# Reordering the closing steps: last chunk's head sum and second norm ahead of the previous chunk's routing, across PE, ACT, DVE and Pool

A Trainium2 kernel in raw Bass, reviewed for correctness before it was run.

## The reference

~~~python
import numpy as np
import jax
import jax.numpy as jnp
def _softmax(x, axis=-1):
    return jax.nn.softmax(x, axis=axis)
def _gelu(x):
    return jax.nn.gelu(x, approximate=True)
def _silu(x):
    return jax.nn.silu(x)
def _sigmoid(x):
    return jax.nn.sigmoid(x)
def _layernorm(x, axis=-1, eps=1e-05):
    m = jnp.mean(x, axis=axis, keepdims=True)
    v = jnp.var(x, axis=axis, keepdims=True)
    return (x - m) / jnp.sqrt(v + eps)
def _scatter_add(tgt, idx, src, axis=0):
    return tgt.at[idx].add(src)
def _segment_sum(src, seg, n):
    return jax.ops.segment_sum(src, seg, n)
kernel_name = 'mk_adaln_d1_jaxref_r8_ac5a52'
def setup_inputs(seed: int=0):
    np.random.seed(seed)
    _w = jnp.asarray
    def _L0_attn_setup():
        import jax, jax.numpy as jnp
        import numpy as np
        import math
        DIM = 128
        H = 16
        D = 64
        M = 64
        B = 1
        N = 256
        def _orf_omega(key):
            blocks = []
            n_blocks = (M + D - 1) // D
            for i in range(n_blocks):
                G = jax.random.normal(jax.random.fold_in(key, i), (D, D), dtype=jnp.float32)
                Q, _ = jnp.linalg.qr(G)
                blocks.append(Q.T)
            return jnp.concatenate(blocks, axis=0)[:M]
        def _phi(x, omega):
            proj = jnp.einsum('bhnd,md->bhnm', x, omega)
            norm = 0.5 * jnp.sum(x * x, axis=-1, keepdims=True)
            return jnp.exp(proj - norm) / math.sqrt(M)
        def _heads(t):
            b, n, _ = t.shape
            return t.reshape(b, n, H, D).transpose(0, 2, 1, 3)
        key = jax.random.key(seed)
        ks = jax.random.split(key, 7)
        inner = H * D
        x = jax.random.normal(ks[0], (B, N, DIM), dtype=jnp.float32)
        omega = _orf_omega(ks[1])
        wq = jax.random.normal(ks[2], (inner, DIM), dtype=jnp.float32) * 0.02
        wk = jax.random.normal(ks[3], (inner, DIM), dtype=jnp.float32) * 0.02
        wv = jax.random.normal(ks[4], (inner, DIM), dtype=jnp.float32) * 0.02
        wo = jax.random.normal(ks[5], (DIM, inner), dtype=jnp.float32) * 0.02
        bo = jnp.zeros((DIM,), dtype=jnp.float32)
        return {'x': x, 'omega': omega, 'wq': wq, 'wk': wk, 'wv': wv, 'wo': wo, 'bo': bo}
    _L0_attn_in = _L0_attn_setup()
    def _L0_ffn_setup():
        import math
        import jax, jax.numpy as jnp
        import numpy as np
        K = 2
        CAP_FACTOR = 1.0
        EPS = 1e-09
        key = jax.random.key(seed)
        ks = jax.random.split(key, 6)
        B, S, D, H, E = (4, 256, 128, 512, 8)
        x = jax.random.normal(ks[0], (B, S, D), jnp.float32)
        wg = jax.random.normal(ks[1], (D, E), jnp.float32) * 0.02
        w1 = jax.random.normal(ks[2], (E, D, H), jnp.float32) * 0.02
        b1 = jnp.zeros((E, H), jnp.float32)
        w2 = jax.random.normal(ks[3], (E, H, D), jnp.float32) * 0.02
        b2 = jnp.zeros((E, D), jnp.float32)
        return {'x': x, 'wg': wg, 'w1': w1, 'b1': b1, 'w2': w2, 'b2': b2}
    _L0_ffn_in = _L0_ffn_setup()
    _L0_c = _w((lambda *s: np.random.randn(*s).astype(np.float32) * 0.05)(4, 128))
    _L0_wmod = _w((lambda *s: np.random.randn(*s).astype(np.float32) * 0.05)(128, 6 * 128) * 128 ** (-0.5))
    _d = {'L0_attn_x': _L0_attn_in['x'], 'L0_attn_omega': _L0_attn_in['omega'], 'L0_attn_wq': _L0_attn_in['wq'], 'L0_attn_wk': _L0_attn_in['wk'], 'L0_attn_wv': _L0_attn_in['wv'], 'L0_attn_wo': _L0_attn_in['wo'], 'L0_attn_bo': _L0_attn_in['bo'], 'L0_ffn_wg': _L0_ffn_in['wg'], 'L0_ffn_w1': _L0_ffn_in['w1'], 'L0_ffn_b1': _L0_ffn_in['b1'], 'L0_ffn_w2': _L0_ffn_in['w2'], 'L0_ffn_b2': _L0_ffn_in['b2'], 'L0_c': _L0_c, 'L0_wmod': _L0_wmod}
    _x0 = _d['L0_attn_x']
    _d['L0_attn_x'] = jax.random.normal(jax.random.fold_in(jax.random.key(seed), 1), (4, 1024, 128), dtype=_x0.dtype)
    del _x0
    return _d
def reference(L0_attn_x, L0_attn_omega, L0_attn_wq, L0_attn_wk, L0_attn_wv, L0_attn_wo, L0_attn_bo, L0_ffn_wg, L0_ffn_w1, L0_ffn_b1, L0_ffn_w2, L0_ffn_b2, L0_c, L0_wmod):
    def _L0_attn_ref(x, omega, wq, wk, wv, wo, bo):
        import jax, jax.numpy as jnp
        import numpy as np
        import math
        DIM = 128
        H = 16
        D = 64
        M = 64
        B = 1
        N = 256
        def _orf_omega(key):
            blocks = []
            n_blocks = (M + D - 1) // D
            for i in range(n_blocks):
                G = jax.random.normal(jax.random.fold_in(key, i), (D, D), dtype=jnp.float32)
                Q, _ = jnp.linalg.qr(G)
                blocks.append(Q.T)
            return jnp.concatenate(blocks, axis=0)[:M]
        def _phi(x, omega):
            proj = jnp.einsum('bhnd,md->bhnm', x, omega)
            norm = 0.5 * jnp.sum(x * x, axis=-1, keepdims=True)
            return jnp.exp(proj - norm) / math.sqrt(M)
        def _heads(t):
            b, n, _ = t.shape
            return t.reshape(b, n, H, D).transpose(0, 2, 1, 3)
        b, n, _ = x.shape
        q = _heads(x @ wq.T)
        k = _heads(x @ wk.T)
        v = _heads(x @ wv.T)
        phi_q = _phi(q, omega)
        phi_k = _phi(k, omega)
        kv = jnp.einsum('bhnm,bhnd->bhnmd', phi_k, v)
        kv_cumsum = jnp.cumsum(kv, axis=2)
        k_cumsum = jnp.cumsum(phi_k, axis=2)
        out = jnp.einsum('bhnm,bhnmd->bhnd', phi_q, kv_cumsum)
        z = 1.0 / (jnp.einsum('bhnm,bhnm->bhn', phi_q, k_cumsum) + 1e-06)
        out = out * z[..., None]
        out = out.transpose(0, 2, 1, 3).reshape(b, n, H * D)
        return out @ wo.T + bo
    def _L0_ffn_ref(x, wg, w1, b1, w2, b2):
        import math
        import jax, jax.numpy as jnp
        import numpy as np
        K = 2
        CAP_FACTOR = 1.0
        EPS = 1e-09
        B, S, D = x.shape
        E = wg.shape[1]
        xt = x.reshape(-1, D)
        N = xt.shape[0]
        cap = int(math.ceil(CAP_FACTOR * K * N / E))
        logits = xt.astype(jnp.float32) @ wg.astype(jnp.float32)
        scores = jax.nn.softmax(logits, axis=-1)
        gvals, gidx = jax.lax.top_k(scores, K)
        gvals = gvals / jnp.clip(gvals.sum(-1, keepdims=True), EPS)
        offset = jnp.zeros((E,), jnp.int32)
        pos_l, keep_l = ([], [])
        for kk in range(K):
            m = jax.nn.one_hot(gidx[:, kk], E, dtype=jnp.int32)
            loc = jnp.cumsum(m, axis=0) - 1 + offset[None, :]
            offset = offset + m.sum(axis=0)
            pos = jnp.take_along_axis(loc, gidx[:, kk:kk + 1], axis=1)[:, 0]
            keep = pos < cap
            pos_l.append(jnp.where(keep, pos, 0))
            keep_l.append(keep)
        pos = jnp.stack(pos_l, axis=1)
        keep = jnp.stack(keep_l, axis=1)
        gvals = gvals * keep
        e_flat = gidx.reshape(-1)
        p_flat = pos.reshape(-1)
        kmask = keep.reshape(-1).astype(x.dtype)
        x_rep = jnp.repeat(xt, K, axis=0)
        disp = jnp.zeros((E, cap, D), x.dtype).at[e_flat, p_flat].add(x_rep * kmask[:, None])
        h = jax.nn.gelu(jnp.einsum('ecd,edh->ech', disp, w1) + b1[:, None, :], approximate=False)
        y = jnp.einsum('ech,ehd->ecd', h, w2) + b2[:, None, :]
        yk = y[e_flat, p_flat]
        w = gvals.reshape(-1).astype(x.dtype)
        out = (yk * w[:, None]).reshape(N, K, D).sum(axis=1)
        return out.reshape(B, S, D)
    x = L0_attn_x
    mod = (_silu(L0_c) @ L0_wmod).reshape(L0_c.shape[0], 6, 1, -1)
    sa, ca, ga, sb, cb, gb = (mod[:, 0], mod[:, 1], mod[:, 2], mod[:, 3], mod[:, 4], mod[:, 5])
    ga = (2 * (ga >= 0) - 1) * jnp.maximum(jnp.abs(ga), 0.25)
    gb = (2 * (gb >= 0) - 1) * jnp.maximum(jnp.abs(gb), 0.25)
    h = _layernorm(x, axis=-1) * (1 + ca) + sa
    x = x + ga * _L0_attn_ref(h, L0_attn_omega, L0_attn_wq, L0_attn_wk, L0_attn_wv, L0_attn_wo, L0_attn_bo)
    h = _layernorm(x, axis=-1) * (1 + cb) + sb
    x = x + gb * _L0_ffn_ref(h, L0_ffn_wg, L0_ffn_w1, L0_ffn_b1, L0_ffn_w2, L0_ffn_b2)
    return x
_drawn_inputs = setup_inputs
def setup_inputs(seed=0):
    import zlib
    import numpy as np
    out = dict(_drawn_inputs(seed))
    spreads = {'L0_attn_bo': (0.0, 0.32), 'L0_ffn_b1': (0.0, 0.8), 'L0_ffn_b2': (0.0, 0.465)}
    factors = {'L0_attn_omega': 8.0,
     'L0_attn_wq': 8.0,
     'L0_attn_wk': 8.0,
     'L0_attn_wv': 8.0,
     'L0_attn_wo': 8.0,
     'L0_ffn_wg': 3.209,
     'L0_ffn_w1': 6.043,
     'L0_ffn_w2': 5.489}
    for name, (base, spread) in spreads.items():
        noise = np.random.default_rng([zlib.crc32(name.encode()), seed]).standard_normal(out[name].shape)
        drawn = base * np.exp(spread * noise) if base else spread * noise
        out[name] = jnp.asarray(drawn.astype(out[name].dtype))
    for name, factor in factors.items():
        out[name] = (out[name] * factor).astype(out[name].dtype)
    return out
~~~

## The kernel before

This version passed the check below.

Parts that the change does not touch are left out, as marked.

~~~python
from contextlib import ExitStack
import concourse.bass as bass
from concourse import mybir
F32 = mybir.dt.float32
F32R = mybir.dt.float32r
BF16 = mybir.dt.bfloat16
I32 = mybir.dt.int32
U32 = mybir.dt.uint32
ALU = mybir.AluOpType
ACT = mybir.ActivationFunctionType
AX = mybir.AxisListType.X
P = 128
def build(nc, x, omega, wq, wk, wv, wo, bo, wg, w1, b1, w2, b2, cond, wmod, out):
    B, S, D = x.shape
    M, DH = omega.shape
    HD = wq.shape[0]
    H = HD // DH
    NP = H // 2
    E, _, HID = w1.shape
    KH = HID // P
    N = B * S
    NCH = N // P
    CPB = S // P
    CAP = (2 * N + E - 1) // E
    NSL = E * CAP // P
    TPE = CAP // P
    GS = 4
    NG = NSL // GS
    RW = D + 3
    BLANK = 8
    VW = DH + 1
    HALF = P // 2
    SKIP = 200000
    FEATURE_SCALE = float(M) ** -0.5
    assert D == P and DH == 64 and M == 64 and E == 8 and CAP % (GS * P) == 0 and HD == 1024
    dispatched = nc.dram_tensor("dispatched", [2 * E * CAP, RW], F32, kind="Internal").ap()
    y_rows = nc.dram_tensor("y_rows", [2 * N, D], F32, kind="Internal").ap()
    with ExitStack() as ctx:
        def sb(name, shape, dt=F32):
            return ctx.enter_context(nc.sbuf_tensor(name, shape, dt))
        sems = {}
        def sem(name):
            if name not in sems:
                sems[name] = ctx.enter_context(nc.semaphore(name))
# ... lines 45 to 80 left out
        psum = [ctx.enter_context(nc.psum_tensor(f"bank{i}", [P, 512], F32)) for i in range(8)]
# ... lines 82 to 90 left out
        def moments(dve, tag, src, st, mv, var, n):
# ... lines 92 to 95 left out
            dve.tensor_scalar(var[:], mv[:, 1:2], 1e-5, None, ALU.add).then_inc(sem(tag + "_var"), 1)
        def rstd(pool, tag, var, rs, n):
            pool.wait_ge(sem(tag + "_var"), n)
            pool.tensor_tensor(rs[:], var[:], power[:], ALU.pow).then_inc(sem(tag + "_rstd"), 1)
# ... lines 100 to 102 left out
        def first_norm(dve, n, par):
            dve.wait_ge(sem("hT_in"), times(n - 1))
            dve.wait_ge(sem("ln1_rstd"), n + 1)
            dve.tensor_scalar(xn[par][:], x_sb[:, bass.ds(n * D, D)], mv1[:, 0:1], rs1[:, 0:1],
                              ALU.subtract, ALU.mult).then_inc(sem("xn_ready"), 1)
        def by_pairs(w, half):
            return w[:].rearrange("p (z t m) -> p t z m", z=2, m=M)[:, half * 4:half * 4 + 4]
        def attention():
            with ExitStack() as tmp:
                def tsb(name, shape, dt=F32):
                    return tmp.enter_context(nc.sbuf_tensor(name, shape, dt))
# ... lines 114 to 165 left out
                WEIGHTS = [(k, half) for k in ("q", "pq", "k", "v", "pk") for half in range(2)]
                SPLIT = {k: 2 * i for i, k in enumerate(("q", "pq", "k", "v", "pk"))}
                MODS = (ga_b, sb_b, cb_b, gb_b)
                MOD_BANK = (6, 6, 2, 3)
                X_PIECES = ((0, 1), (1, 2), (3, 9), (12, 10), (22, 10))
# ... lines 171 to 177 left out
                TURNS = {0: ["q0", "k0", "v0", "pq0", "pk0"], 1: ["q1", "k1", "v1", "pq1", "pk1"],
# ... lines 179 to 181 left out
                BANK = {k: b for b, ks in TURNS.items() for k in ks}
                BEFORE = {k: ks[i - 1] for ks in TURNS.values() for i, k in enumerate(ks)}
# ... lines 184 to 196 left out
                with nc.Block(no_gpsimd_drain=True) as block:
                    @block.tensor
                    def _(pe):
# ... lines 200 to 244 left out
                        def attend_state(g, c, par, j):
                            if g == 0:
                                if c >= 2:
                                    pe.wait_ge(sem("lg_out"), c - 1)
                            else:
                                for z in range(2):
# ... lines 251 to 393 left out
                        def keep_busy(n):
                            for i in range(n):
                                pe.transpose(psum[0][:, 0:P], ident[:], ident[:])
                        def routing_T(c, par):
                            if c <= NCH:
                                pe.wait_ge(sem("o2_out"), c)
                            pe.wait_ge(sem("h2_ready"), c - 1)
                            pe.transpose(psum[BANK["h2T"]][:, 0:P], h2_cur[par][:, 0:D], ident[:]).then_inc(sem("h2T_in"), 1)
                        def routing_logits(c):
                            pe.wait_ge(sem("h2T_out"), c - 1)
                            pe.matmul(psum[BANK["lg"]][:, 0:E], h2T[:], wg_sb[:], start=True, stop=True).then_inc(sem("lg_in"), 1)
                        def routing_rank(c):
                            o = psum[BANK["rank"]]
                            if c < NCH:
                                pe.wait_ge(sem("gain1_out"), c + 1)
                            pe.wait_ge(sem("hot_ready"), c - 1)
                            pe.matmul(o[:, 0:2 * E], tri[:], hot[:], start=True, stop=True)
                            pe.matmul(o[:, 2 * E:4 * E], ones[:], hot[:], start=True, stop=True).then_inc(sem("rank_in"), 1)
                        def add_heads(c):
                            pe.wait_ge(sem("attT0_out"), c)
                            pe.wait_ge(sem("attT1_out"), c)
                            if c < NCH:
                                pe.wait_ge(sem("gain1_out"), c + 1)
                            for t in range(NP):
                                mm = pe.matmul(psum[BANK["wo"]][:, 0:D], attT[:, t, :], woT[:, t, :], start=(t == 0), stop=(t == NP - 1))
                            mm.then_inc(sem("wo_in"), 1)
                        def closing_steps():
                            c, par = NCH, NCH % 2
                            attend_state(1, c - 1, 1 - par, CPB - 1)
                            keep_busy(6)
                            attend(1, c - 1, 1 - par, CPB - 1)
                            keep_busy(12)
                            attended_T(0, c)
                            routing_T(c, par)
                            attended_T(1, c)
                            routing_logits(c)
                            keep_busy(4)
                            add_heads(c)
                            routing_rank(c)
                            c, par = NCH + 1, 1 - par
                            keep_busy(24)
                            routing_T(c, par)
                            keep_busy(2)
                            routing_logits(c)
                            keep_busy(8)
                            routing_rank(c)
                            keep_busy(48)
                        def step(c, b, j):
                            if isinstance(c, int) and c >= NCH:
                                if c == NCH:
                                    closing_steps()
                                return
                            par = j % 2
                            nxt = 1 - par
                            front, back, tail = live(c, 1), live(c), live(c, -1)
                            last = live(c, -2)
                            if front:
                                pe.wait_ge(sem("h_split"), c + 2)
# ... lines 452 to 469 left out
                            if front:
                                project("v0", c, nxt)
                                project("v1", c, nxt)
                            if last:
                                routing_T(c, par)
                            if front:
                                project("pq0", c, nxt)
                                project("pq1", c, nxt)
                            if last:
                                routing_logits(c)
                            if live(c, 2):
                                pe.wait_ge(sem("gain0_out"), c + 1)
                                pe.wait_ge(sem("xn_ready"), c + 3)
                                pe.transpose(psum[BANK["hT"]][:, 0:P], xn[par][:], ident[:]).then_inc(sem("hT_in"), 1)
                            if tail:
                                attended_T(0, c)
# ... lines 486 to 502 left out
                    def _(act):
# ... lines 504 to 517 left out
                        def shift_scale(c, b, j, par):
                            act.wait_ge(sem("hT_in"), c + 3)
                            act.wait_ge(sem("h_split"), c + 2)
                            own = bass.ds(b + (j + 2) // CPB, 1)
                            rows = psum[7 if c < 0 else BANK["hT"]][:, 0:P].unsqueeze(1).to_broadcast([P, 2, P])
                            act.activation(h_full[:], rows, ACT.Identity, bias=sa_col[:, own], scale=ca_col[:, own])
                            act.activation(h_hi[par][:], rows, ACT.Identity, bias=sa_col[:, own],
                                           scale=ca_col[:, own]).then_inc(sem("hT_out"), 1)
                        def values(c, nxt):
                            for half in range(2):
                                act.wait_ge(sem(f"v{half}_in"), c + 2)
                                act.copy(v_sb[nxt][:, half * 8:half * 8 + 8, 0:DH],
                                         psum[half][:].rearrange("p (h d) -> p h d", d=DH)).then_inc(sem(f"v{half}_out"), 1)
                        def weight_hi(n):
                            k, half = WEIGHTS[n]
                            act.wait_ge(sem("wT_filled"), n + 1)
                            act.copy(by_pairs(wT_hi[k], half), weight_bank(n)[:].rearrange("p (t z m) -> p t z m", z=2, m=M)).then_inc(sem("wT_hi_done"), 1)
                        def modulation_out(m):
                            act.wait_ge(sem("mod_filled"), m + 2)
                            if MODS[m] is cb_b:
                                act.activation(MODS[m][:, 0:B * D], psum[MOD_BANK[m]][:], ACT.Copy, bias=1.0).then_inc(sem("mod_used"), 1)
                            else:
                                act.copy(MODS[m][:, 0:B * D], psum[MOD_BANK[m]][:]).then_inc(sem("mod_used"), 1)
                        def opening():
                            act.dma_start(c_nat[:], cond).then_inc(sem("s_c"), 16)
# ... lines 543 to 566 left out
                            exps("k", -1, 0)
                            modulation_out(1)
                            modulation_out(2)
                            modulation_out(3)
                            for half in range(2):
                                act.wait_ge(sem("woT_filled"), half + 1)
                                act.copy(woT[:, half * 4:half * 4 + 4, :].rearrange("p j d -> p (j d)"), psum[4 + half][:]).then_inc(sem("woT_ready"), 1)
                        def step(c, b, j):
                            par = j % 2
                            nxt = 1 - par
                            front, back, tail = live(c, 1), live(c), live(c, -1)
                            def features_T_out(k, half):
                                act.wait_ge(sem(f"t{k}{half}_in"), c + 1)
                                act.activation(phiT[k][par if k == "q" else 0][:, half * 4:half * 4 + 4, :].rearrange("p a b -> p (a b)"),
                                               psum[BANK[f"t{k}{half}"]][:], ACT.Copy, scale=FEATURE_SCALE).then_inc(sem(f"t{k}{half}_out"), 1)
                            last = live(c, -2)
                            if front:
                                squares("q", c)
                            if back:
                                features_T_out("q", 0)
                                features_T_out("k", 0)
                            if front:
                                squares("k", c)
                            if back:
                                features_T_out("q", 1)
                                features_T_out("k", 1)
                            if front:
                                values(c, nxt)
                            if last:
                                act.wait_ge(sem("h2T_in"), c - 1)
                                act.copy(h2T[:], psum[BANK["h2T"]][:, 0:P]).then_inc(sem("h2T_out"), 1)
                                act.wait_ge(sem("lg_in"), c - 1)
                                act.copy(lg_now[:], psum[BANK["lg"]][:, 0:E]).then_inc(sem("lg_out"), 1)
                            if live(c, 2):
                                shift_scale(c, b, j, par)
                            if tail:
                                for half in range(2):
                                    act.wait_ge(sem(f"attT{half}_in"), c)
                                    act.copy(attT[:, half * 4:half * 4 + 4, :].rearrange("p a b -> p (a b)"),
                                             psum[BANK[f"attT{half}"]][:]).then_inc(sem(f"attT{half}_out"), 1)
                            if front:
                                exps("q", c, nxt)
                            if last:
                                act.wait_ge(sem("choose_step"), 4 * (c - 1) - 1)
                                act.wait_ge(sem("weight_step"), times(4 * (c - 2)))
                                act.activation(prob[:], below[:], ACT.Exp, accum_out=total[:]).then_inc(sem("prob_ready"), 1)
                                if c == NCH + 1:
                                    act.activation(gelu_begun[:], power[:], ACT.Gelu)
                            if front:
                                exps("k", c, nxt)
                        opening()
                        on_steps(act, step)
                    @block.vector
                    def _(dve):
                        def sum_squares(k, c):
                            dve.wait_ge(sem(f"{k}1_out"), c + 2)
# ... lines 623 to 633 left out
                        def weight_lo(n):
                            k, half = WEIGHTS[n]
                            dve.wait_ge(sem("wT_hi_done"), n + 1)
                            dve.tensor_tensor(by_pairs(wT_lo[k], half), weight_bank(n)[:].rearrange("p (t z m) -> p t z m", z=2, m=M),
                                              by_pairs(wT_hi[k], half).bitcast(F32), ALU.subtract).then_inc(sem("wT_split"), 1)
                        def condition(n):
                            if n == 0:
# ... lines 641 to 705 left out
                        def step(c, b, j):
# ... lines 707 to 730 left out
                            def state_add(g):
                                dve.wait_ge(sem(f"gain{g}_in"), c + 1)
                                pairs = slice(4 * g, 4 * g + 4)
                                early, late = (psum[BANK[k]][:, 0:4 * VW].rearrange("p (a w) -> p a w", w=VW)
                                               for k in (f"early{g}", f"late{g}"))
                                done = sem("mid_ready") if j < CPB - 1 else sem(f"gain{g}_out")
# ... lines 737 to 741 left out
                                if j < CPB - 1:
                                    dve.wait_ge(sem("mid_ready"), 2 * gains(b, j) + g + 1)
                                    dve.scalar_tensor_tensor(out=state[nxt][:, pairs, :], in0=late, scalar=FEATURE_SCALE,
                                                             in1=mid[:, pairs, :], op0=ALU.mult, op1=ALU.add)\
                                       .then_inc(sem(f"gain{g}_out"), 1)
                            def choose():
                                n = c - 1
                                dve.wait_ge(sem(f"sent{par}"), times(32 * ((c - 2) >> 1)))
                                dve.wait_ge(sem("lg_out"), n)
                                dve.max(top[:], lg_now[:]).then_inc(sem("choose_step"), 1)
                                dve.wait_ge(sem("choose_step"), 4 * n - 3)
                                dve.max_index(best[:], top[:], lg_now[:]).then_inc(sem("choose_step"), 1)
                                dve.tensor_scalar(below[:], top[:], top[:, 0:1], None, ALU.subtract).then_inc(sem("choose_step"), 1)
                                dve.wait_ge(sem("choose_step"), 4 * n - 2)
                                dve.tensor_copy(best_f[:], best[:, 0:2]).then_inc(sem("choose_step"), 1)
                                dve.wait_ge(sem("choose_step"), 4 * n)
                                dve.tensor_scalar(hot[:, 0:E], iota_e[:], best_f[:, 0:1], None, ALU.is_equal)
                                dve.tensor_scalar(hot[:, E:2 * E], iota_e[:], best_f[:, 1:2], -1.0, ALU.is_equal, ALU.mult)\
                                   .then_inc(sem("hot_ready"), 1)
                            def find_places():
                                n = c - 1
                                dve.wait_ge(sem("rank_in"), n)
                                dve.tensor_tensor(place[:], psum[BANK["rank"]][:, 0:2 * E], taken[:], ALU.add).then_inc(sem("slot_step"), 1)
                                dve.tensor_tensor(taken[:], psum[BANK["rank"]][:, 2 * E:4 * E], taken[:], ALU.add).then_inc(sem("rank_out"), 1)
                            def find_slots():
                                n = c - 1
                                dve.wait_ge(sem("slot_step"), 5 * n - 4)
# ... lines 769 to 772 left out
                                                         op0=ALU.mult, op1=ALU.add).then_inc(sem("slot_step"), 1)
                                dve.wait_ge(sem("slot_step"), 5 * n - 2)
                                dve.tensor_tensor(place[:], place[:], hot[:], ALU.mult).then_inc(sem("slot_step"), 1)
                                dve.wait_ge(sem("slot_step"), 5 * n - 1)
                                dve.tensor_reduce(slot_f[:], place[:].rearrange("p (k e) -> p k e", e=E), AX, ALU.add).then_inc(sem("slot_step"), 1)
                                dve.wait_ge(sem("slot_step"), 5 * n)
                                dve.tensor_tensor(slot[par][:], slot_f[:], sign[:], ALU.mult).then_inc(sem("slot_ready"), 1)
                            def last_norm(c):
                                n, own = c - 1, slice((B - 1) * D, B * D)
                                dve.wait_ge(sem("wo_out"), c)
                                dve.tensor_tensor(upd[1][:], upd[0][:], ga_b[:, own], ALU.mult).then_inc(sem("norm2_step"), 1)
                                dve.wait_ge(sem("norm2_step"), 3 * c - 2)
                                dve.tensor_tensor(x2_now[:], x_sb[:, n * D:c * D], upd[1][:], ALU.add).then_inc(sem("x2_ready"), 1)
                                dve.wait_ge(sem("x2_ready"), c)
                                moments(dve, "ln2", x2_now[:], st2, mv2, var2, c)
                                dve.wait_ge(sem("ln2_rstd"), c)
                                dve.tensor_scalar(xn2[:], x2_now[:], mv2[:, 0:1], rs2[:, 0:1], ALU.subtract, ALU.mult).then_inc(sem("norm2_step"), 1)
                                dve.wait_ge(sem("norm2_step"), 3 * c - 1)
                                dve.tensor_tensor(xm2[:], xn2[:], cb_b[:, own], ALU.mult).then_inc(sem("norm2_step"), 1)
                                dve.wait_ge(sem("norm2_step"), 3 * c)
                                dve.wait_ge(sem(f"sent{nxt}"), 32 * (n >> 1))
                                dve.wait_ge(sem("h2T_in"), c - 2)
                                dve.tensor_tensor(h2_cur[nxt][:, 0:D], xm2[:], sb_b[:, own], ALU.add).then_inc(sem("h2_ready"), 1)
                                dve.wait_ge(sem("w1_in0"), 16)
                                dve.tensor_copy(w1_hi[0], w1_nat[0][:]).then_inc(sem("w1_hi_done"), 1)
                                dve.wait_ge(sem("w1_hi_done"), 1)
                                dve.tensor_tensor(w1_lo[0], w1_nat[0][:], w1_hi[0].bitcast(F32), ALU.subtract).then_inc(sem("w1_split"), 1)
                            last = live(c, -2)
                            if isinstance(c, int) and c == 0:
                                dve.wait_ge(sem("later_loads"), 16 * 6)
                            if c < 2:
                                bound_gate(c)
                            if front:
                                sum_squares("q", c)
                            if live(c, 3):
                                first_moments(dve, c + 3)
                            if front:
                                sum_squares("k", c)
                            if tail:
                                normalise(1, c - 1)
                            if back:
                                state_add(0)
                                mask(0)
                                mask(1)
                            if front:
                                exponent("q", 0, c)
                                exponent("q", 1, c)
                            if live(c, 3):
                                first_norm(dve, c + 3, nxt)
                            if last:
                                choose()
                            if back:
                                state_add(1)
                            if front:
                                exponent("k", 0, c)
                            if last:
                                find_places()
                            if front:
                                exponent("k", 1, c)
                            if back:
                                normalise(0, c)
                            if last and c >= NCH:
                                find_slots()
                            if tail:
                                dve.wait_ge(sem("x2_ready"), times(c - 1))
                                dve.wait_ge(sem("wo_in"), c)
                                dve.tensor_tensor(upd[0][:], psum[BANK["wo"]][:, 0:D], bo_b[:], ALU.add).then_inc(sem("wo_out"), 1)
                            if last and c < NCH:
                                find_slots()
                            if c == NCH:
                                last_norm(c)
                            elif tail:
                                dve.wait_ge(sem("x2_ready"), c)
                                moments(dve, "ln2", x2_now[:], st2, mv2, var2, c)
                        opening()
                        on_steps(dve, step)
                    @block.gpsimd
                    def _(pool):
                        def low(n):
                            pool.wait_ge(sem("hT_out"), n + 1)
                            pool.tensor_tensor(h_lo[n % 2][:], twice(h_full)[:, 0:P + HALF], twice(h_hi[n % 2])[:, 0:P + HALF].bitcast(F32), ALU.subtract).then_inc(sem("h_split"), 1)
                        def opening():
                            pool.memset(om_blk[:], 0.0).then_inc(sem("ident_ready"), 1)
                            pool.memset(ident[:], 0.0).then_inc(sem("p_chain"), 1)
                            pool.memset(causal[:], 1.0).then_inc(sem("p_chain"), 1)
                            pool.wait_ge(sem("p_chain"), 2)
                            pool.affine_select(out=ident[:], in_=ident[:], compare_op=ALU.not_equal, fill=1.0, base=0,
# ... lines 860 to 871 left out
                            def iota(t, step, base, mult=0):
                                pool.iota(t, pattern=[[step, t.shape[1]]], base=base, channel_multiplier=mult,
                                               allow_small_or_imprecise_dtypes=True).then_inc(sem("tables"), 1)
                            iota(token[:], 1, 0, NCH)
                            pool.iota(slot_number[:].rearrange("p (g t) -> p g t", t=GS), pattern=[[GS * P, NG], [1, GS]], base=0,
                                      channel_multiplier=GS, allow_small_or_imprecise_dtypes=True).then_inc(sem("tables"), 1)
# ... lines 878 to 885 left out
                            pool.wait_ge(sem("tables"), 12)
                            rstd(pool, "ln1", var1, rs1, 1)
                            for i in range(2):
                                pool.memset(v_sb[i][:, :, DH:VW], 1.0).then_inc(sem("p_chain"), 1)
                            pool.wait_ge(sem("p_chain"), 6)
                            low(0)
                            rstd(pool, "ln1", var1, rs1, 2)
                            low(1)
                            rstd(pool, "ln1", var1, rs1, 3)
                        def step(c, b, j):
                            par = j % 2
                            nxt = 1 - par
                            last = live(c, -2)
                            def find_weights():
                                n = c - 1
# ... lines 901 to 905 left out
                                pool.wait_ge(sem("weight_step"), 4 * n - 2)
                                pool.tensor_tensor(both[:], both[:], inverse[:], ALU.pow).then_inc(sem("weight_step"), 1)
                                pool.wait_ge(sem("weight_step"), 4 * n - 1)
                                pool.tensor_scalar(h2_cur[par][:, D + 1:D + 3], prob[:, 0:2], both[:, 0:1], None, ALU.mult).then_inc(sem("weight_step"), 1)
                            def scatter():
                                pool.wait_ge(sem("weight_step"), 4 * (c - 1))
                                pool.wait_ge(sem("slot_ready"), c - 1)
                                for k in range(2):
                                    pool.indirect_dma_start(
                                        out=dispatched[:, :], in_=h2_cur[par][:], in_offset=None,
                                        out_offset=bass.IndirectOffsetOnAxis(ap=slot[par][:, k:k + 1].bitcast(U32), axis=0),
                                        bounds_check=2 * E * CAP - 1, oob_is_err=False).then_inc(sem(f"sent{par}"), 16)
                            if isinstance(c, int) and c == NCH:
                                pool.wait_ge(sem(f"sent{nxt}"), 32 * ((c - 1) >> 1))
                                pool.tensor_copy(h2_cur[nxt][:, D:D + 1], token[:, c - 1:c])
                                find_weights()
                                rstd(pool, "ln2", var2, rs2, c)
                                scatter()
                                pool.wait_ge(sem("x2_ready"), c)
                                pool.tensor_copy(x_sb[:, (c - 1) * D:c * D], x2_now[:])
                                return
                            if live(c, 3):
                                rstd(pool, "ln1", var1, rs1, c + 4)
                            if live(c, 2):
                                low(c + 2)
                            if last:
                                find_weights()
                            if live(c, -1):
                                n = c - 1
                                own = bass.ds((b + (j - 1) // CPB) * D, D)
                                xs = x_sb[:, bass.ds(n * D, D)]
                                pool.wait_ge(sem("wo_out"), c)
                                pool.tensor_tensor(upd[1][:], upd[0][:], ga_b[:, own], ALU.mult).then_inc(sem("norm2_step"), 1)
                                pool.wait_ge(sem("norm2_step"), 3 * c - 2)
                                pool.tensor_tensor(x2_now[:], xs, upd[1][:], ALU.add).then_inc(sem("x2_ready"), 1)
                                rstd(pool, "ln2", var2, rs2, c)
                                pool.wait_ge(sem("x2_ready"), c)
                                pool.tensor_copy(xs, x2_now[:])
                                pool.wait_ge(sem("ln2_rstd"), c)
                                pool.tensor_scalar(xn2[:], x2_now[:], mv2[:, 0:1], rs2[:, 0:1], ALU.subtract, ALU.mult).then_inc(sem("norm2_step"), 1)
                                pool.wait_ge(sem("norm2_step"), 3 * c - 1)
                                pool.tensor_tensor(xm2[:], xn2[:], cb_b[:, own], ALU.mult).then_inc(sem("norm2_step"), 1)
                                pool.wait_ge(sem("norm2_step"), 3 * c)
                                pool.wait_ge(sem(f"sent{nxt}"), times(32 * (n >> 1)))
                                pool.wait_ge(sem("h2T_in"), times(c - 2))
                                pool.tensor_copy(h2_cur[nxt][:, D:D + 1], token[:, bass.ds(n, 1)])
                                pool.tensor_tensor(h2_cur[nxt][:, 0:D], xm2[:], sb_b[:, own], ALU.add).then_inc(sem("h2_ready"), 1)
                            if last:
                                scatter()
                            if isinstance(c, int) and c == 1:
                                for i in range(2):
                                    pool.wait_ge(sem(f"blanked{i}"), 16 * (E * CAP // (P * BLANK)))
                        opening()
                        on_steps(pool, step)
                        for par in range(2):
                            pool.wait_ge(sem(f"sent{par}"), 16 * NCH)
                    @block.sync
                    def _(sp):
# ... lines 964 to 985 left out
                        for e in range(2):
                            sp.dma_start(w1_nat[e][:], w1_rows[e * P:(e + 1) * P, :]).then_inc(sem(f"w1_in{e}"), 16)
                            sp.dma_start(w2_sb[e][:], w2_rows[:, e * KH:(e + 1) * KH, :]).then_inc(sem(f"w2_in{e}"), 16)
                        for i in range(2 * N // (P * BLANK)):
# ... lines 990 to 996 left out
        def experts():
            with ExitStack() as tmp:
                def tsb(name, shape, dt=F32):
                    return tmp.enter_context(nc.sbuf_tensor(name, shape, dt))
                GW = GS * P
                HC = CPB // 2
                NPASS = NCH // HC
# ... lines 1004 to 1018 left out
                GPE = TPE // GS
                BODY = 2 * GPE
                WARM = 40
                BETWEEN = 12
                FIRST = GS // 2
                CLOSING = 158
                BY_PE = (3, 5, 7)
# ... lines 1026 to 1031 left out
                LAST_BANKS = (7, 0, 1, 6)
# ... lines 1033 to 1039 left out
                with nc.Block(no_gpsimd_drain=True) as block:
                    @block.sync
                    def _(sp):
                        def step(g, j, w, e):
# ... lines 1044 to 1054 left out
                            if j % GPE == 0 and at_least(e, 1) and exists(e + 1):
                                sp.wait_ge(sem("w1_split"), e)
                                sp.dma_start(w1_nat[1 - w][:], w1_rows[bass.ds((e + 1) * P, P), :]).then_inc(sem(f"w1_in{1 - w}"), 16)
                        on_groups(sp, step)
                        for par in range(2):
# ... lines 1060 to 1083 left out
                    def _(pe):
# ... lines 1085 to 1100 left out
                        def step(g, j, w, e):
# ... lines 1102 to 1117 left out
                            pe.wait_ge(sem("rowsT_split"), g + 1)
                            pe.wait_ge(sem("w1_split"), e + 1)
                            for k in range(KH):
                                pe.wait_ge(sem(f"hid{k}_out"), g)
                                o, ks = psum[2 + k][:], slice(k * P, (k + 1) * P)
                                pe.matmul(o, w1_hi[w][:, ks], rowsT_hi[par][:], start=True, stop=False)
                                pe.matmul(o, w1_lo[w][:, ks], rowsT_hi[par][:], start=False, stop=False)
                                pe.matmul(o, w1_hi[w][:, ks], rowsT_lo[par][:], start=False, stop=True).then_inc(sem(f"hid{k}_in"), 1)
                        for i in range(WARM):
                            pe.transpose(psum[5][:, 0:P], ident[:], ident[:])
# ... lines 1128 to 1138 left out
                    def _(act):
                        for part in range(2):
                            first_rows(act, 1, part)
                        def step(g, j, w, e):
                            par = j % 2
                            act.wait_ge(sem("rowsT_in"), g + 1)
                            act.wait_ge(sem("hid3_in"), times(g - 1))
                            act.copy(rowsT_hi[par][:], psum[par][:]).then_inc(sem("rowsT_hi_done"), 1)
                            act.wait_ge(sem("y_in"), times(g - 1))
                            for k in range(KH):
# ... lines 1149 to 1160 left out
                    def _(dve):
                        def split_w1(e, w, g):
                            dve.wait_ge(sem(f"w1_in{w}"), ((e >> 1) + 1) * 16)
                            dve.wait_ge(sem("hid3_in"), times(g))
                            dve.tensor_copy(w1_hi[w], w1_nat[w][:]).then_inc(sem("w1_hi_done"), 1)
                            dve.wait_ge(sem("w1_hi_done"), e + 1)
                            dve.tensor_tensor(w1_lo[w], w1_nat[w][:], w1_hi[w].bitcast(F32), ALU.subtract).then_inc(sem("w1_split"), 1)
                        def merge_tile(g, t, par):
                            return dve.scalar_tensor_tensor(out=rows[par][:, t, :], in0=region[1][par][:, t, :],
# ... lines 1170 to 1212 left out
                        def step(g, j, w, e):
                            par = j % 2
                            dve.wait_ge(sem("rowsT_hi_done"), g + 1)
                            dve.tensor_tensor(rowsT_lo[par][:], psum[par][:], rowsT_hi[par][:].bitcast(F32), ALU.subtract).then_inc(sem("rowsT_split"), 1)
                            if j % GPE == 1 and exists(e + 1):
                                split_w1(e + 1, 1 - w, g - 1)
# ... lines 1219 to 1250 left out
_INS = ["L0_attn_x", "L0_attn_omega", "L0_attn_wq", "L0_attn_wk", "L0_attn_wv", "L0_attn_wo", "L0_attn_bo",
        "L0_ffn_wg", "L0_ffn_w1", "L0_ffn_b1", "L0_ffn_w2", "L0_ffn_b2", "L0_c", "L0_wmod"]
_OUTS = [((4, 1024, 128), "float32")]
def kernel(**inputs):
# ... lines 1255 to 1260 left out
    for name in _INS:
        a = _np.ascontiguousarray(inputs[name])
        arrays[f"in_{name}_dram"] = a
        args.append(nc.dram_tensor(f"in_{name}_dram", a.shape, _mybir.dt.from_np(a.dtype), kind="ExternalInput").ap())
    for i, (shape, dtype) in enumerate(_OUTS):
        dt = _mybir.dt.from_np(_np.dtype(dtype))
        args.append(nc.dram_tensor(f"out_{i}_dram", shape, dt, kind="ExternalOutput").ap())
# ... lines 1268 to 1272 left out
~~~

## The change

At the closing step c = NCH, the last chunk's attention projection and second layer norm form the critical chain, while routing of the chunk before it has slack. The change lets the tensor engine run both attended transposes and `add_heads` first, and moves the routing transpose and logits behind them, with the scalar engine's copies in the same order. On the vector engine `choose` now fills the wait for the reciprocal deviation inside `last_norm`, and `find_places` and `find_slots` follow the new rows. Pool computes the deviation before the gate weights, and the first expert's weight split moves to step NCH + 1.

~~~diff
--- before.py
+++ after.py
@@ -423,13 +423,13 @@
                             keep_busy(6)
                             attend(1, c - 1, 1 - par, CPB - 1)
                             keep_busy(12)
                             attended_T(0, c)
-                            routing_T(c, par)
                             attended_T(1, c)
-                            routing_logits(c)
                             keep_busy(4)
                             add_heads(c)
+                            routing_T(c, par)
+                            routing_logits(c)
                             routing_rank(c)
                             c, par = NCH + 1, 1 - par
                             keep_busy(24)
                             routing_T(c, par)
@@ -578,8 +578,13 @@
                             def features_T_out(k, half):
                                 act.wait_ge(sem(f"t{k}{half}_in"), c + 1)
                                 act.activation(phiT[k][par if k == "q" else 0][:, half * 4:half * 4 + 4, :].rearrange("p a b -> p (a b)"),
                                                psum[BANK[f"t{k}{half}"]][:], ACT.Copy, scale=FEATURE_SCALE).then_inc(sem(f"t{k}{half}_out"), 1)
+                            def logits_out():
+                                act.wait_ge(sem("h2T_in"), c - 1)
+                                act.copy(h2T[:], psum[BANK["h2T"]][:, 0:P]).then_inc(sem("h2T_out"), 1)
+                                act.wait_ge(sem("lg_in"), c - 1)
+                                act.copy(lg_now[:], psum[BANK["lg"]][:, 0:E]).then_inc(sem("lg_out"), 1)
                             last = live(c, -2)
                             if front:
                                 squares("q", c)
                             if back:
@@ -591,20 +596,19 @@
                                 features_T_out("q", 1)
                                 features_T_out("k", 1)
                             if front:
                                 values(c, nxt)
-                            if last:
-                                act.wait_ge(sem("h2T_in"), c - 1)
-                                act.copy(h2T[:], psum[BANK["h2T"]][:, 0:P]).then_inc(sem("h2T_out"), 1)
-                                act.wait_ge(sem("lg_in"), c - 1)
-                                act.copy(lg_now[:], psum[BANK["lg"]][:, 0:E]).then_inc(sem("lg_out"), 1)
+                            if last and c != NCH:
+                                logits_out()
                             if live(c, 2):
                                 shift_scale(c, b, j, par)
                             if tail:
                                 for half in range(2):
                                     act.wait_ge(sem(f"attT{half}_in"), c)
                                     act.copy(attT[:, half * 4:half * 4 + 4, :].rearrange("p a b -> p (a b)"),
                                              psum[BANK[f"attT{half}"]][:]).then_inc(sem(f"attT{half}_out"), 1)
+                            if c == NCH:
+                                logits_out()
                             if front:
                                 exps("q", c, nxt)
                             if last:
                                 act.wait_ge(sem("choose_step"), 4 * (c - 1) - 1)
@@ -784,20 +788,19 @@
                                 dve.wait_ge(sem("norm2_step"), 3 * c - 2)
                                 dve.tensor_tensor(x2_now[:], x_sb[:, n * D:c * D], upd[1][:], ALU.add).then_inc(sem("x2_ready"), 1)
                                 dve.wait_ge(sem("x2_ready"), c)
                                 moments(dve, "ln2", x2_now[:], st2, mv2, var2, c)
+                                choose()
                                 dve.wait_ge(sem("ln2_rstd"), c)
                                 dve.tensor_scalar(xn2[:], x2_now[:], mv2[:, 0:1], rs2[:, 0:1], ALU.subtract, ALU.mult).then_inc(sem("norm2_step"), 1)
                                 dve.wait_ge(sem("norm2_step"), 3 * c - 1)
                                 dve.tensor_tensor(xm2[:], xn2[:], cb_b[:, own], ALU.mult).then_inc(sem("norm2_step"), 1)
                                 dve.wait_ge(sem("norm2_step"), 3 * c)
                                 dve.wait_ge(sem(f"sent{nxt}"), 32 * (n >> 1))
                                 dve.wait_ge(sem("h2T_in"), c - 2)
                                 dve.tensor_tensor(h2_cur[nxt][:, 0:D], xm2[:], sb_b[:, own], ALU.add).then_inc(sem("h2_ready"), 1)
-                                dve.wait_ge(sem("w1_in0"), 16)
-                                dve.tensor_copy(w1_hi[0], w1_nat[0][:]).then_inc(sem("w1_hi_done"), 1)
-                                dve.wait_ge(sem("w1_hi_done"), 1)
-                                dve.tensor_tensor(w1_lo[0], w1_nat[0][:], w1_hi[0].bitcast(F32), ALU.subtract).then_inc(sem("w1_split"), 1)
+                                find_places()
+                                find_slots()
                             last = live(c, -2)
                             if isinstance(c, int) and c == 0:
                                 dve.wait_ge(sem("later_loads"), 16 * 6)
                             if c < 2:
@@ -818,30 +821,33 @@
                                 exponent("q", 0, c)
                                 exponent("q", 1, c)
                             if live(c, 3):
                                 first_norm(dve, c + 3, nxt)
-                            if last:
+                            if last and c != NCH:
                                 choose()
                             if back:
                                 state_add(1)
                             if front:
                                 exponent("k", 0, c)
-                            if last:
+                            if last and c != NCH:
                                 find_places()
                             if front:
                                 exponent("k", 1, c)
                             if back:
                                 normalise(0, c)
-                            if last and c >= NCH:
-                                find_slots()
                             if tail:
                                 dve.wait_ge(sem("x2_ready"), times(c - 1))
                                 dve.wait_ge(sem("wo_in"), c)
                                 dve.tensor_tensor(upd[0][:], psum[BANK["wo"]][:, 0:D], bo_b[:], ALU.add).then_inc(sem("wo_out"), 1)
-                            if last and c < NCH:
+                            if last and c != NCH:
                                 find_slots()
                             if c == NCH:
                                 last_norm(c)
+                            elif c == NCH + 1:
+                                dve.wait_ge(sem("w1_in0"), 16)
+                                dve.tensor_copy(w1_hi[0], w1_nat[0][:]).then_inc(sem("w1_hi_done"), 1)
+                                dve.wait_ge(sem("w1_hi_done"), 1)
+                                dve.tensor_tensor(w1_lo[0], w1_nat[0][:], w1_hi[0].bitcast(F32), ALU.subtract).then_inc(sem("w1_split"), 1)
                             elif tail:
                                 dve.wait_ge(sem("x2_ready"), c)
                                 moments(dve, "ln2", x2_now[:], st2, mv2, var2, c)
                         opening()
@@ -917,10 +923,10 @@
                                         bounds_check=2 * E * CAP - 1, oob_is_err=False).then_inc(sem(f"sent{par}"), 16)
                             if isinstance(c, int) and c == NCH:
                                 pool.wait_ge(sem(f"sent{nxt}"), 32 * ((c - 1) >> 1))
                                 pool.tensor_copy(h2_cur[nxt][:, D:D + 1], token[:, c - 1:c])
+                                rstd(pool, "ln2", var2, rs2, c)
                                 find_weights()
-                                rstd(pool, "ln2", var2, rs2, c)
                                 scatter()
                                 pool.wait_ge(sem("x2_ready"), c)
                                 pool.tensor_copy(x_sb[:, (c - 1) * D:c * D], x2_now[:])
                                 return
~~~

## The check

The check is the build for the chip, then a run in the instruction-level simulator with its race detector on. The run must end, and the outputs must be finite and agree with the reference within bounds. The ways it can end:

A. it passes
B. a data race: two accesses to the same memory (SBUF, PSUM or DRAM) that nothing orders, a PSUM bank conflict among them
C. a semaphore race: a wait that different increments can meet, or an increment or clear that is not ordered with a wait and can change what the wait sees
D. deadlock or hang: instructions wait on each other for ever, whether the build finds the cycle, the simulator stops, or the run times out
E. NaN or inf turns up in an output or on the way
F. wrong values: finite, but they differ from the reference by more than the check allows
G. a read of memory that was never written or still holds another tile's data, or an access out of bounds
H. the build refuses the kernel: no space, an operand or instruction that the hardware rules do not allow, or a check of the builder such as low-precision accumulation
I. the chip stops the program with an error

## The review, before the run

NCH = 32, so the affected steps are c = 32 (norm of chunk 31, routing of chunk 30) and c = 33 (routing of chunk 31).

**Ordering removed by the change.** Previously PE ran `routing_T(32)`, which waits `h2_ready` 31, before `add_heads(32)`. ACT also copied the logits before the attT copies. So `wo_in` 32 implied that Pool had finished the norm of step 31. DVE's `choose()`, waiting `lg_out` 31, also stood ahead of `last_norm`. Now `add_heads` precedes `routing_T`, the attT copies precede `logits_out`, and `choose` comes after `moments`. In the visible code, nothing that DVE waits on before its first `last_norm` instruction depends on the end of Pool's step 31. The remaining Pool link is `x2_ready` 31, which Pool raises before its `xn2` and `xm2` work.

**norm2_step, the least trusted place.** Pool adds three per step.
- In step 31 the values are 91 (`upd[1]`), 92 (`xn2`) and 93 (`xm2`).
- Pool waits 92 before `xm2` and 93 before writing `h2_cur`.
- At c = 32 DVE writes `upd[1]` with `.then_inc(sem("norm2_step"), 1)`, intended as 94.

DVE reaches that instruction after `x2_ready` 31 and `wo_in` 32. Pool may still be in its `rstd`, the copy to `xs`, or `xn2`. If the count is 91, DVE's increment makes it 92. Pool's wait for 92 is then met without `xn2` having completed, so `xm2` may read unfinished rows. The wait for 93 can be met early in the same way. Pool finishing first in simulated time would be luck; no semaphore orders the two.

DVE's own wait for 94 needs all 93 Pool increments plus its own. That still protects `x2_now` and `mv2` from being overwritten under Pool's reads. The fault is the wait that two engines' increments can satisfy.

**Other shared counters.**
- `x2_ready` 32 comes after the wait for 94, so it is ordered after Pool's 31.
- `h2_ready` 32 comes after `choose`, hence after `lg_out` 31 and `h2_ready` 31: safe.
- The later `norm2_step` increments (95, 96) also follow `choose`: safe.

**Deadlock.**
- `ln2_rstd` 32 needs `ln2_var` 32 and Pool's earlier work, its wait for `sent1` ≥ 480 included, but no longer `prob_ready` 31, now that Pool runs `rstd` before `find_weights`: no cycle.
- `choose` needs `lg_out` 31, which needs PE past `add_heads`, already passed through `wo_in`.
- `find_places` needs `rank_in` 31, which needs `hot_ready` 31 from `choose`.
- `routing_T(33)` needs `h2_ready` 32, issued before `find_places`.

A hidden wait of `attended_T(1)` on `h2T_out` would hang, but nothing shown requires one.

**PSUM.** `h2T` follows `o2` in its bank. `wo` and `rank` follow the gain-1 tenants. `add_heads` now precedes `routing_T` with no wait on `wo_out`, so a bank shared by `wo` and `h2T` would race. The bank table is partly hidden, so this stays a smaller doubt. `keep_busy` still uses bank 0, which none of the moved slots uses.

**Buffers.**
- `upd[0]` and `upd[1]`: Pool's reads are closed by `x2_ready` 31.
- `h2_cur[1]`: `sent1` ≥ 480 matches 15 scatters of 32.
- `slot[0]`: `sent0` ≥ 480 matches as well.
- `lg_now`, `below`, `prob`: step 33 is ordered by `lg_in` 32, `lg_out` 32 and `weight_step`.
- `hot`: its readers finish before `choose` of step 33.
- The w1 split still gives `w1_hi_done` 1 and `w1_split` 1, before the expert phase.

**Branches and numerics.** `c != NCH` and `c == NCH + 1` sit beside comparisons already made on the same `c`. `choose`, `find_places` and `find_slots` each run exactly once per routed chunk. No arithmetic, shape or dtype changes.

A 0.12, B 0.17, C 0.58, D 0.08, E 0.01, F 0.02, G 0.01, H 0.01, I 0.00.

Forecast: C.

## The result

The version failed with a semaphore race.

~~~text
SemaphoreRace: DVE (I-12388) increments semaphore 203:norm2_step from 93 to 94 and is not ordered after Pool (I-13645)'s wait for it >= 92, which can be met by Pool (I-13643) (incremented it to 92) and also by this update: on hardware the wait may pass after either.
~~~

## The repair

A later version passed the same check. Against the failing version:

~~~diff
--- before.py
+++ after.py
@@ -778,18 +778,19 @@
                                 dve.wait_ge(sem("slot_step"), 5 * n - 2)
                                 dve.tensor_tensor(place[:], place[:], hot[:], ALU.mult).then_inc(sem("slot_step"), 1)
                                 dve.wait_ge(sem("slot_step"), 5 * n - 1)
                                 dve.tensor_reduce(slot_f[:], place[:].rearrange("p (k e) -> p k e", e=E), AX, ALU.add).then_inc(sem("slot_step"), 1)
                                 dve.wait_ge(sem("slot_step"), 5 * n)
                                 dve.tensor_tensor(slot[par][:], slot_f[:], sign[:], ALU.mult).then_inc(sem("slot_ready"), 1)
                             def last_norm(c):
                                 n, own = c - 1, slice((B - 1) * D, B * D)
                                 dve.wait_ge(sem("wo_out"), c)
+                                dve.wait_ge(sem("norm2_step"), 3 * (c - 1))
                                 dve.tensor_tensor(upd[1][:], upd[0][:], ga_b[:, own], ALU.mult).then_inc(sem("norm2_step"), 1)
                                 dve.wait_ge(sem("norm2_step"), 3 * c - 2)
                                 dve.tensor_tensor(x2_now[:], x_sb[:, n * D:c * D], upd[1][:], ALU.add).then_inc(sem("x2_ready"), 1)
                                 dve.wait_ge(sem("x2_ready"), c)
                                 moments(dve, "ln2", x2_now[:], st2, mv2, var2, c)
                                 choose()
                                 dve.wait_ge(sem("ln2_rstd"), c)
                                 dve.tensor_scalar(xn2[:], x2_now[:], mv2[:, 0:1], rs2[:, 0:1], ALU.subtract, ALU.mult).then_inc(sem("norm2_step"), 1)
                                 dve.wait_ge(sem("norm2_step"), 3 * c - 1)
~~~

## Why

**The count.** N is 4096 and P is 128, so NCH is 32. Pool adds three to `norm2_step` per chunk. In trip c = 31 it reaches 91 with `upd[1]`, 92 with `xn2` and 93 with `xm2`. It waits for `3 * c - 2` = 91 before `x2_now`, for `3 * c - 1` = 92 before `xm2`, and for `3 * c` = 93 before `h2_cur`.

At c = 32 the norm belongs to DVE. `last_norm` multiplies into `upd[1]` and adds one to the same semaphore, meant to be the 94th.

**The race.** In the visible code, DVE's last link with Pool's trip 31 before that multiply is `x2_ready` 31. Pool raises `x2_ready` after its wait for 91 but before `xn2`, so of that trip's three waits only the wait for 91 is ordered before DVE's update. At that moment the count may be 91. DVE's one would make it 92, and Pool's wait for 92 would pass with `xn2` unfinished. The wait for 93 has the same weakness.

The message fits these numbers. An increment "from 93 to 94" is the first DVE multiply. The wait "for it >= 92" is the one in front of `xm2` of trip 31, and the Pool update to 92 is `xn2` of that trip. In the simulated run Pool had already made its three increments, since DVE found 93. The checker objects to the missing order.

**What the change took away.** At least three visible chains had made DVE late enough, and each of these was sufficient alone:
- PE ran `routing_T(c, par)`, which waits for `h2_ready` 31, before `add_heads(c)`. So `wo_in` 32 followed the end of Pool's norm work in trip 31.
- ACT waited for `h2T_in` 31 before its attT copies, and `add_heads` waits for those copies.
- DVE ran `choose()`, which waits for `lg_out` 31, before `last_norm(c)`.

The change moves the first behind `add_heads`, the second behind the attT copies, and the third into `last_norm` after `moments`.

**The repair.** One line is added, and nothing else differs: `dve.wait_ge(sem("norm2_step"), 3 * (c - 1))`. It waits for 93 before DVE's first increment. DVE has not added to the semaphore before that line and Pool does not add to it in trip 32, so only Pool's own 93 increments can meet the wait.

The 93rd comes from `xm2`, which stands after Pool's wait for 92, so that wait has passed before DVE updates. Pool's wait for 93 may still be pending. Its threshold has been reached by then, however, so DVE's update cannot be what meets it.

This is a cure, because it orders the two engines. It makes DVE wait only for `xm2` of chunk 30, not for that chunk's routing, so the reordering is kept.

**What is not settled.** A separate semaphore for DVE's three steps should also remove the ambiguity, but DVE's wait for 94 also keeps its write of `x2_now` behind Pool's reads in trip 31, so DVE would still need an order after Pool's `xn2`, such as a wait for Pool's 92, before that write (not run). The repaired version passed with every other line of the change intact, so that check found no further fault in them. No run shows how close DVE comes to Pool in time on hardware.

## On a chip

The early release is possible on a chip, since the code lets DVE's increment stand in for Pool's, but no run shows that it produces wrong rows. The Trainium skill's GPSIMD Engine Reference says that completion means the data has landed in SBUF and warns of stale reads of partitions that a different core wrote. `xn2` and `xm2` work row by row, so each core reads its own partitions, and whether such a read could be stale is not settled by anything shown.

## The review in hindsight

The review was right. The deciding step was to list what DVE still waits on before its first `last_norm` instruction, find `x2_ready` 31 as the remaining link to Pool, and notice that Pool raises it "before its `xn2` and `xm2` work". The arithmetic then followed: "If the count is 91, DVE's increment makes it 92. Pool's wait for 92 is then met without `xn2` having completed". The tool named that wait and that update. The review also foresaw that simulated time might show Pool first, and the step from 93 to 94 confirms that Pool's three increments came first.

It did not say why the wait for 91 escapes: `x2_ready` 31 stands behind it in Pool's order. That is an omission, not an error. The smaller doubts about a shared `wo` and `h2T` bank and a hidden `h2T_out` wait did not come true, as the repaired version passed with those lines unchanged.

## What to carry to other kernels

When work moves earlier, write down which cross-engine orders the old sequence gave for free, and check that each one the new sequence still needs is enforced by some wait. If two engines take turns incrementing one counting semaphore, check that the second's first increment is ordered after the first's final one, by a wait on that count or by another chain; without such an order it may satisfy a wait that the first engine still has pending. A run in which the counts arrive in the intended sequence does not show that they must.
